# A change to a kernel

A Trainium2 kernel in raw Bass. Each change is traced through the code before it is run; then its result is given, and at the end why.

## The inputs

The reference program's inputs, by name, type and shape:

~~~text
L0_attn_x: float32 [16, 512, 128]
L0_attn_W_q: float32 [128, 128]
L0_attn_b_q: float32 [128]
L0_attn_W_k: float32 [128, 128]
L0_attn_b_k: float32 [128]
L0_attn_W_v: float32 [128, 128]
L0_attn_b_v: float32 [128]
L0_attn_W_o: float32 [128, 128]
L0_attn_b_o: float32 [128]
L0_attn_rel_k_table: float32 [5, 8]
L0_attn_rel_v_table: float32 [5, 8]
L0_ffn_router_w: float32 [8, 128]
L0_ffn_router_bias: float32 [8]
L0_ffn_sw1: float32 [128, 256]
L0_ffn_sw3: float32 [128, 256]
L0_ffn_sw2: float32 [256, 128]
L0_ffn_ew1: float32 [8, 128, 128]
L0_ffn_ew2: float32 [8, 128, 128]
~~~

## The kernel

This version passes the check below. Parts that the changes do not touch are left out, as marked.

~~~python
from contextlib import ExitStack
import numpy as np
import concourse.bass as bass
from concourse import mybir
F32 = mybir.dt.float32
F16 = mybir.dt.float16
BF16 = mybir.dt.bfloat16
U32 = mybir.dt.uint32
ALU = mybir.AluOpType
ACT = mybir.ActivationFunctionType
AX = mybir.AxisListType
P = 128
NSEQ, SEQ = 16, 512
NT = SEQ // P
H, D = 16, 8
NPAIR, NGRP = H // 2, H // 4
# ... lines 17 to 21 left out
STACK = TERMS * D
M_ROW = P - 2
PBUF = 4
NE, HR, HS = 8, 128, 256
NC = HS // P
DIAG = P + 1
WIDTH = [SEQ - P * kt for kt in range(NT)]
# ... lines 29 to 36 stand in the diff
WIDE_ORDER = [what for _, what in sorted([(AT[w], w) for w in ("v", "oT", "xT", "oproj", "qk")]
# ... lines 38 to 44 stand in the diff
        self.F, self.A, self.B, self.C = self._on(t0).values()
        self.f, self.a, self.b, self.c = t0, t0 - 1, t0 - 2, t0 - 3
    @staticmethod
    def _on(t):
        return {stage: 0 <= t - lag < NSEQ for lag, stage in enumerate("FABC")}
    def seq(self, s0):
        return s0 if self.u is None else self.u * 2 + s0
    def at(self, count, rate):
        return count if self.u is None else self.u * (2 * rate) + count
    def _uses(self, order, what):
        before = sum(self._on(t)[STAGE[w]] for t in range(self.t0) for w in order)
# ... lines 56 to 58 left out
    def wide(self, what):
        n = self._uses(WIDE_ORDER, what)
        return self.at(n, len(WIDE_ORDER)), n % 2
    def wide_before(self, what):
        n = self._uses(WIDE_ORDER, what) // 2
        return n if self.u is None else self.u * len(WIDE_ORDER) + n
# ... lines 65 to 72 left out
class Ffn:
    def __init__(self, s0, u=None):
        self.s0, self.u = s0, u
    def seq(self, s0):
        return s0 if self.u is None else self.u * 2 + s0
    def at(self, extra, rate):
        n = rate * self.s0 + extra
        return n if self.u is None else self.u * (2 * rate) + n
# ... lines 81 to 94 left out
class Own:
# ... lines 96 to 102 left out
        self.st = st
# ... lines 104 to 112 left out
        self.st, self.first = Step(0, f.u), self.n
# ... lines 114 to 116 left out
    def mark(self, ins):
        ins.then_inc(self.sem, 1)
        self.n += 1
    def settle(self, apart=None):
        self.eng.wait_ge(self.sem, self.st.at(self.n, self.per_step))
        if apart is not None:
            self.eng.sem_inc(apart, 1)
def need(eng, sem, value):
    if not isinstance(value, int) or value > 0:
        eng.wait_ge(sem, value)
def wait_apart(eng, sem, value, passed):
    need(eng, sem, value)
    eng.sem_inc(passed, 1)
def block_kernel(nc, x, W_q, b_q, W_k, b_k, W_v, b_v, W_o, b_o, rel_k, rel_v,
                 router_w, router_bias, sw1, sw3, sw2, ew1, ew2, out):
    ctx = ExitStack()
    with ctx:
        def sb(name, shape, dt=F32):
            return ctx.enter_context(nc.sbuf_tensor(name, shape, dt))
        def sem(name):
            return ctx.enter_context(nc.semaphore(name))
# ... lines 138 to 148 left out
        wo = sb("wo", [P, P])
        rwT = sb("rwT", [P, NE])
        bq = sb("bq", [P, 1])
        bk_in = sb("bk_in", [P, 1])
# ... lines 153 to 161 stand in the diff
        xr = sb("xr", [P, NSEQ, SEQ])
        xnT_dram = nc.dram_tensor("xnT_dram", [NSEQ, P, SEQ], F32, kind="Internal").ap()
        logit = sb("logit", [P, NSEQ, NT * NE])
        st1 = sb("st1", [P, NT, 6])
        mv1 = sb("mv1", [P, NT, 2])
        var1 = sb("var1", [P, NT])
        rs1 = sb("rs1", [P, NT])
        xn = sb("xn", [P, NT, P])
        xnT = sb("xnT", [P, 1 + SEQ])
        qf = sb("qf", [P, SEQ])
        kf = sb("kf", [P, SEQ])
# ... lines 173 to 176 left out
        e0 = sb("e0", [P, SEQ])
        e1 = sb("e1", [P, SEQ])
        s_rows = sb("s_rows", [64, SEQ])
        s_tok = sb("s_tok", [P, 2, NT, H])
# ... lines 181 to 186 left out
        v_near = sb("v_near", [P, 2, NT, P])
# ... lines 188 to 190 left out
        vp = [sb(f"vp{i}", [P, NT, H, 32]) for i in range(2)]
# ... lines 192 to 199 left out
        oT = sb("oT", [P, SEQ])
        y = sb("y", [P, NT, P])
        st2 = sb("st2", [P, NT, 6])
        mv2 = sb("mv2", [P, NT, 2])
        var2 = sb("var2", [P, NT])
        rs2 = sb("rs2", [P, NT])
        z = y
        st3 = sb("st3", [P, NT, 6])
        mv3 = sb("mv3", [P, NT, 2])
        var3 = sb("var3", [P, NT])
        rs3 = sb("rs3", [P, NT])
        xn2 = y
# ... lines 212 to 242 left out
        f_tok = prob[2][:, 1, 0:SEQ]
        result = prob[0][:, 1, 0:SEQ]
        ps_exp = [ctx.enter_context(nc.psum_tensor(f"ps_exp{i}", [P, SEQ], F32)) for i in range(2)]
        ps_wide = [ctx.enter_context(nc.psum_tensor(f"ps_wide{i}", [P, 2, SEQ], F32)) for i in range(2)]
# ... lines 247 to 256 stand in the diff
        S = {n: sem(n) for n in names}
        x_loaded = [S["x_loaded0"], S["x_loaded1"], S["x_loaded2"]]
# ... lines 259 to 265 stand in the diff
        def split_heads(v):
            return v.rearrange("(hf p4 b d) -> b hf d p4", hf=2, b=2, d=D)
        passed = {n: S["passed_" + n] for n in ("sp", "pool", "dve", "pe")}
        block = ctx.enter_context(nc.Block())
        @block.sync
        def _(sp):
            def load(dst, src):
                sp.dma_start(dst, src, allow_slow_non_contiguous=True).then_inc(S["attn_loaded"], 16)
            sp.dma_start(xr[:, 0, :].rearrange("p (i d) -> p i d", i=NT), x_v[:, 0]).then_inc(x_loaded[0], 16)
            for dst, src in ((wq_in, W_q), (wk_in, W_k), (wv, W_v), (wo, W_o)):
                load(dst[:, :], src)
            load(rwT[:, :], router_w.rearrange("e d -> d e"))
            for dst, src in ((bq, b_q), (bk_in, b_k)):
                for c in range(4):
                    load(dst[32 * c:32 * c + 32, :], split_heads(src)[c // 2, c % 2])
            for r in range(3):
# ... lines 282 to 289 stand in the diff
            def stacks_out(st, s, half):
                par, prs = s % 2, slice(4 * half, 4 * half + 4)
                if st.u is None and s < 2:
                    sp.wait_ge(S["k_rows"], 4 * s + 4)
                    sp.wait_ge(S["q_rows"], s + 1)
                for stks, parts in (((qs[par], qs[par]), (qh, qh, ql, ql)), (ks[par], (kh, kl, kh, kl))):
                    for b, stk in enumerate(stks):
                        for r, part in enumerate(parts):
                            lo = 64 * b + D * r
                            src = 64 * b + 32 * half
                            sp.dma_start(stk[lo:lo + D, prs, :], part[src:src + 32, :]).then_inc(stacks[par][half], 16)
            def maxima_out(st, s, half):
                wait_apart(sp, S["misc_free"], st.misc(f"m{half}") + 1, passed["sp"])
                for b in range(2):
                    row = M_ROW + b
                    sp.dma_start(qs[s % 2][row:row + 1, 4 * half:4 * half + 4, :],
                                 mT[half][b:H // 2:2, :]).then_inc(mrow[half], 16)
            def step(st):
# ... lines 308 to 315 left out
                if st.t0 == NSEQ + 1:
                    sp.wait_ge(S["exp_full"], SLOTS * (NSEQ - 1))
                    for dst, src in ((sw1_s, sw1), (sw3_s, sw3), (sw2_s, sw2.rearrange("(c p) d -> p c d", p=P)),
                                     (ew1_s, ew1.rearrange("e d h -> d e h")), (ew2_s, ew2.rearrange("e h d -> h e d"))):
                        sp.dma_start(dst, src).then_inc(S["ffn_loaded"], 16)
                if st.F:
                    wait_apart(sp, S["qk_split"], st.at(2 * (st.f + 1), 2), passed["sp"])
# ... lines 323 to 326 left out
                if st.C:
                    wait_apart(sp, S["misc_free"], st.misc("xn2") + 1, passed["sp"])
                    sp.dma_start(xnT_dram[st.seq(st.c)], xn2T[:, :]).then_inc(S["xnT_stored"], 16)
# ... lines 330 to 333 left out
            sp.wait_ge(S["av_full"], NGRP * NSEQ)
            sp.wait_ge(S["xnT_stored"], 16 * NSEQ)
# ... lines 336 to 346 left out
        def _(pool):
# ... lines 348 to 369 left out
            for i in range(2):
                pool.memset(vp[i][:, :, :, :], 0.0).then_inc(S["pool_own"], 1)
            pool.wait_ge(S["pool_own"], 2)
            for i in range(2):
                pool.memset(vp[i][:, :, :, D:D + 1], 1.0).then_inc(S["const_ready"], 1)
            pool.wait_ge(S["const_ready"], N_POOL_CONST)
            for i in range(2):
                for b in range(2):
                    pool.memset(ks[i][b][:, :, :].bitcast(F32), 0.0).then_inc(S["k_rows"], 1)
                for b in range(2):
                    pool.wait_ge(S["k_rows"], 4 * i + 2 + b)
                    v = ks[i][b][96:P, :, :]
                    pool.affine_select(out=v, in_=v, compare_op=ALU.not_equal, fill=-M_UNIT, base=96 - M_ROW - b,
                                       pattern=[[0, NPAIR], [0, SEQ]], channel_multiplier=1).then_inc(S["k_rows"], 1)
                pool.wait_ge(S["k_rows"], 4 * i + 4)
# ... lines 385 to 389 left out
                pool.affine_select(out=sel_e[:, :, :], in_=sel_e[:, :, :], compare_op=ALU.not_equal, fill=1.0,
                                   base=-NE * r, pattern=[[-1, NE], [0, P]],
                                   channel_multiplier=1).then_inc(S["ffn_const"], 1)
            pool.wait_ge(S["ffn_const"], 6)
# ... lines 394 to 404 stand in the diff
                               st.at(2 * NPAIR * NT * st.b + 2 * NT * pr + 2 * kt + 2, 2 * NPAIR * NT), passed["pool"])
                    w = min(DIAG, WIDTH[kt])
                    v = prob[pr % PBUF][:, :, START[kt]:START[kt] + w]
                    pool.affine_select(out=v, in_=v, compare_op=ALU.is_ge, fill=0.0, base=-2,
                                       pattern=[[0, 2], [1, w]], channel_multiplier=-1).then_inc(S["p_masked"], 1)
# ... lines 410 to 416 stand in the diff
                cols = slice(half * 64, half * 64 + 64)
                for n in range(2):
                    a = v_near[:, n, :, cols].rearrange("p t (h d) -> p t h d", d=D)
                    o = pv_near[:, n, :, cols].rearrange("p t (h d) -> p t h d", d=D)
                    pb = p01[:, n, :, hs].unsqueeze(3).to_broadcast([P, NT, 8, D])
                    own.mark(pool.tensor_tensor(o, a, pb, ALU.mult))
                pool.tensor_tensor(p_near[s % 2][:, :, hs], p01[:, 0, :, hs], p01[:, 1, :, hs],
                                   ALU.add).then_inc(S["near_ready"], 1)
                own.settle()
                pool.tensor_tensor(near[s % 2][:, :, cols], pv_near[:, 0, :, cols], pv_near[:, 1, :, cols],
# ... lines 427 to 453 stand in the diff
            def end_of(f, seq, st0):
                wait_apart(pool, S["stats4"], f.at(st0 + 1, 1), passed["pool"])
                own2.mark(pool.tensor_scalar(var2[:, :], mv2[:, :, 1], 1.0, EPS, ALU.mult, ALU.add))
                own2.settle()
                pool.tensor_tensor(rs2[:, :], var2[:, :], neg_half[:, :], ALU.pow).then_inc(S["rstd4"], 1)
                pool.wait_ge(S["z4_ready"], f.at(st0 + 1, 1))
                need(pool, S["stored"], f.at(16 * st0, 16))
                pool.tensor_tensor(result, xr[:, seq, :], z[:, :, :].rearrange("p i d -> p (i d)"),
                                   ALU.add).then_inc(S["out_ready"], 1)
# ... lines 463 to 470 left out
        def _(act):
            def exp_unit(st, pr, n):
                i = 2 * NT * pr + n
                kt, b = n // 2, n % 2
                act.wait_ge(S["exp_full"], st.at(2 * NPAIR * NT * st.b + i + 1, 2 * NPAIR * NT))
# ... lines 476 to 478 left out
                act.activation(prob[pr % PBUF][:, b, START[kt]:START[kt] + w], ps_exp[b][:, 0:w], ACT.Exp,
                               scale=SCALE).then_inc(S["exp_done"], 1)
            def xT_out(st):
                n, unit = st.wide("xT")
                act.wait_ge(S["wide_full"], n + 1)
                act.copy(xnT[:, 1:1 + SEQ], ps_wide[unit][:, 0, :]).then_inc(wide_free[unit], 1)
            def qk_out(st):
                n, unit = st.wide("qk")
                act.wait_ge(S["wide_full"], n + 1)
                if st.t0 == 0:
                    act.wait_ge(S["const_ready"], N_CONST)
                if st.f > 0:
                    for half in range(2):
                        act.wait_ge(stacks[(st.f - 1) % 2][half], st.at(256 * ((st.f - 1) // 2 + 1), 128))
                    act.wait_ge(S["e_ready"], st.at(2 * st.f, 2))
                for i, (f, hi, bias) in enumerate(((qf, qh, bq), (kf, kh, bk))):
# ... lines 495 to 500 stand in the diff
                need(act, S["xnT_stored"], st.at(16 * st.c, 16))
                act.copy(oT[:, :], ps_wide[unit][:, 0, :]).then_inc(wide_free[unit], 1)
            def s_rows_out(st):
                act.wait_ge(S["misc_full"], st.misc("e_sums") + 1)
                act.copy(s_rows[:, :], ps_misc[0:64, :]).then_inc(S["misc_free"], 1)
            def av_out(st, s, g):
                act.wait_ge(S["av_full"], st.at(NGRP * s + g + 1, NGRP))
                act.copy(av_s[g % 2][:, :], ps_av[:, :]).then_inc(S["av_copied"], 1)
            def xn2T_out(st):
                act.wait_ge(S["misc_full"], st.misc("xn2") + 1)
                act.copy(xn2T[:, :], ps_misc[:, :]).then_inc(S["misc_free"], 1)
            def mT_out(st, s, half):
                act.wait_ge(S["misc_full"], st.misc(f"m{half}") + 1)
                if s > 0:
                    act.wait_ge(mrow[half], st.at(32 * s, 32))
                act.copy(mT[half][:, :], ps_misc[:, :].bitcast(F16)[0:H // 2, 0:SEQ]).then_inc(S["misc_free"], 1)
            def p_near_exp(st, s, half):
                act.wait_ge(S["d_ready"], st.at(2 * s + half + 1, 2))
                need(act, S["near_ready"], st.at(4 * (s - 1) + 2 * half + 2, 4))
                hs = slice(half * 8, half * 8 + 8)
                act.activation(p01[:, :, :, hs].rearrange("p n t h -> p (n t) h"),
                               d01[:, :, :, hs].rearrange("p n t h -> p (n t) h"), ACT.Exp,
                               scale=SCALE).then_inc(S["p_ready"], 1)
            def step(st):
                def exps(pr, units=range(2 * NT)):
# ... lines 526 to 566 stand in the diff
            act.wait_ge(S["misc_free"], Step(NSEQ + 2).misc("logits") + 1)
            act.activation(logit[:, :, :], logit[:, :, :], ACT.Exp, scale=-1.0).then_inc(S["logits_exp"], 1)
            def gateT_out(f, ahead):
                act.wait_ge(S["gateT_full"], f.at(ahead + 1, 1))
                act.copy(gateT[:, :], ps_misc[:, :].bitcast(BF16)[0:64, 0:SEQ]).then_inc(S["gateT_ready"], 1)
            def end_out(f, s):
                act.wait_ge(S["second_done"], f.at(len(UNITS) * (s + 1), len(UNITS)))
                act.copy(fT, ps_av[:, :]).then_inc(S["fT_ready"], 1)
            def ffn(f):
                if f.s0 == 0:
                    act.wait_ge(S["av_full"], NGRP * NSEQ)
                    gateT_out(f, 0)
                for i, (kind, k) in enumerate(UNITS):
                    if kind == "c":
# ... lines 581 to 583 left out
                        act.activation(tanh_u, ps_wide[1][:, 0, :], ACT.Tanh, scale=0.5).then_inc(S["act_ready"], 1)
# ... lines 585 to 596 left out
        def _(dve):
            own = Own(dve, S["dve_own"], CHAIN_DVE)
            def ready(ins):
                ins.then_inc(S["const_ready"], 1)
            for i in range(2):
                dve.memset(qs[i][:, :, :].bitcast(F32), 0.0).then_inc(S["q_rows"], 1)
            dve.wait_ge(S["attn_loaded"], 16 * N_ATTN_LOADS)
            dve.wait_ge(S["const_ready"], N_POOL_CONST)
            for dst, src in ((wq, wq_in), (wk, wk_in)):
                for b in range(2):
                    ready(dve.tensor_copy(dst[:, 64 * b:64 * b + 64].rearrange("p (hf d p4) -> p hf d p4", hf=2, d=D),
                                          src[:, :].rearrange("p (hf p4 b d) -> p b hf d p4", hf=2, b=2, d=D)[:, b]))
            ready(dve.tensor_reduce(head_sum[:, 0:H], head_sel[:, :, :, :].rearrange("p d pr b -> p (pr b) d"),
# ... lines 610 to 643 stand in the diff
                    for half in range(2):
# ... lines 645 to 671 stand in the diff
                dve.wait_ge(S["wide_full"], n + 1)
                dve.tensor_reduce(mx[:, qt, 2 * pr:2 * pr + 2], ps_wide[unit][:, :, 0:P * (qt + 1)], AX.X,
                                  ALU.max).then_inc(wide_free[unit], 1)
            def s_tok_out(st):
                dve.wait_ge(S["misc_full"], st.misc("s_tok") + 1)
                src = ps_misc[:, 0:NT * 64].rearrange("p (t n r) -> p n t r", t=NT, n=2)[:, :, :, 0:H]
                for n in range(2):
                    last = dve.tensor_copy(s_tok[:, n], src[:, n])
                    if n == 0:
                        own.mark(last)
                last.then_inc(S["misc_free"], 1)
                dve.wait_ge(S["misc_free"], st.misc("s_tok") + 1)
            def max_half(st, s, half):
                hs = slice(half * 8, half * 8 + 8)
                then = st if half == 0 else Step(st.t0 - 1, st.u)
                for i in (1, 2):
                    what = f"s{NPAIR * NT // 2 * (half + 1) - i}"
                    dve.wait_ge(wide_free[then.wide(what)[1]], then.wide_before(what) + 1)
# ... lines 690 to 694 left out
                dve.tensor_scalar(m16[:, :, hs], mx[:, :, hs], 1.0 / M_UNIT, None, ALU.mult).then_inc(S["m16_ready"], 1)
                dve.wait_ge(S["m16_ready"], st.at(2 * s + half + 1, 2))
# ... lines 697 to 701 left out
                last.then_inc(S["d_ready"], 1)
            def av_tok_out(st, s, g):
                dve.wait_ge(S["misc_full"], st.misc(f"av{g}") + 1)
                if g == 0:
                    dve.wait_ge(S["near_ready"], st.at(4 * s + 2, 4))
                if g == 2:
                    dve.wait_ge(S["near_ready"], st.at(4 * s + 4, 4))
                need(dve, S["o_ready"], st.at(NGRP * s + g, NGRP))
                v = ps_misc[:, :].rearrange("p (t j c) -> p t j c", t=NT, j=4)
                par = s % 2
                own.mark(dve.tensor_tensor(den[:, :, :], v[:, :, :, D], p_near[par][:, :, 4 * g:4 * g + 4], ALU.add))
                cols = slice(4 * g * D, 4 * g * D + 4 * D)
                dve.tensor_tensor(num[:, :, :, :], v[:, :, :, 0:D], near[par][:, :, cols].rearrange(
                    "p t (j d) -> p t j d", d=D), ALU.add).then_inc(S["misc_free"], 1)
                own.settle()
                own.mark(dve.reciprocal(rden[:, :, :], den[:, :, :]))
                own.settle()
                dve.wait_ge(S["misc_free"], st.misc(f"av{g}") + 1)
                dve.tensor_tensor(o_tok[:, :, cols].rearrange("p t (j d) -> p t j d", d=D), num[:, :, :, :],
                                  rden[:, :, :].unsqueeze(3).to_broadcast([P, NT, 4, D]),
                                  ALU.mult).then_inc(S["o_ready"], 1)
            def y_out(st):
                n, unit = st.wide("oproj")
# ... lines 725 to 742 stand in the diff
            def step(st):
                own.begin(st)
                def maxima(lo, hi):
                    if st.A:
                        for i in range(lo, hi):
# ... lines 748 to 790 stand in the diff
                own.end()
            steps(dve, step)
            own2 = Own(dve, S["dve_own2"], CHAIN_FFN)
            own2.st = Step(0)
            dve.wait_ge(S["logits_exp"], 1)
            own2.mark(dve.tensor_scalar(logit[:, :, :], logit[:, :, :], 1.0, None, ALU.add))
            own2.settle()
            own2.mark(dve.reciprocal(logit[:, :, :], logit[:, :, :]))
            own2.settle()
# ... lines 800 to 803 left out
            def gates(f, ahead):
# ... lines 805 to 836 left out
                dve.tensor_tensor(gate3[:, :, 2 * NE:3 * NE], gate_r[:, :, :], gate3[:, :, NE:2 * NE],
                                  ALU.subtract).then_inc(S["chosen_ready"], 1)
# ... lines 839 to 889 left out
        def _(pe):
            def wide(st, what):
                _, unit = st.wide(what)
                need(pe, wide_free[unit], st.wide_before(what))
                return ps_wide[unit]
# ... lines 895 to 897 left out
            def exp_unit(st, pr, n):
# ... lines 899 to 902 left out
                if n == 0 and pr % 4 == 0:
                    pe.wait_ge(mrow[pr // 4], st.at(32 * (st.b + 1), 32))
                w = WIDTH[kt]
                pe.matmul(ps_exp[b][:, 0:w], ks[par][b][:, pr, P * kt:P * kt + P], qs[par][:, pr, P * kt:SEQ],
                          start=True, stop=True).then_inc(S["exp_full"], 1)
            def s_unit(st, i):
                pr, qt = i // NT, i % NT
                par = st.a % 2
                if qt == 0 and pr % 4 == 0:
                    pe.wait_ge(stacks[par][pr // 4], st.at(256 * (st.a // 2 + 1), 128))
                if i == 0 and st.a < 2:
                    pe.wait_ge(S["k_rows"], 4 * st.a + 4)
                    pe.wait_ge(S["q_rows"], st.a + 1)
# ... lines 916 to 924 left out
                last.then_inc(S["wide_full"], 1)
            def av_part(st, s, g, kt):
                par = s % 2
                n = NPAIR * NT * s
                pe.wait_ge(S["p_masked"], st.at(n + NT * (2 * g + 1) + kt + 1, NPAIR * NT))
# ... lines 930 to 936 stand in the diff
                    last = pe.matmul(ps_av[32 * j:32 * j + 32, P * kt:SEQ], vp[par][:, kt, 4 * g + j, :],
                                     prob[pr % PBUF][:, b, START[kt]:START[kt] + w],
                                     start=(kt == 0), stop=(kt == NT - 1))
                if kt == NT - 1:
                    last.then_inc(S["av_full"], 1)
            def transposes(dst, src, unit, done):
                for i in range(NT):
                    last = pe.transpose(dst(i), src(i), unit)
                last.then_inc(done, 1)
            def x_transpose(st):
                u = wide(st, "xT")
                pe.wait_ge(S["xn_ready"], st.at(st.f + 1, 1))
                transposes(lambda i: u[:, 0, i * P:i * P + P], lambda i: xn[:, i, :], ident[:, :], S["wide_full"])
            def qk(st):
                u = wide(st, "qk")
                pe.wait_ge(wide_free[st.wide("xT")[1]], st.wide_before("xT") + 1)
                pe.matmul(u[:, 0, :], wq[:, :], xnT[:, 1:1 + SEQ], start=True, stop=True)
                pe.matmul(u[:, 1, :], wk[:, :], xnT[:, 1:1 + SEQ], start=True, stop=True).then_inc(S["wide_full"], 1)
            def values(st):
# ... lines 956 to 960 left out
                last.then_inc(S["wide_full"], 1)
            def o_transpose(st):
                u = wide(st, "oT")
                pe.wait_ge(S["o_ready"], st.at(NGRP * (st.c + 1), NGRP))
                transposes(lambda i: u[:, 0, i * P:i * P + P], lambda i: o_tok[:, i, :], ident[:, :], S["wide_full"])
            def o_proj(st):
                u = wide(st, "oproj")
                pe.wait_ge(wide_free[st.wide("oT")[1]], st.wide_before("oT") + 1)
                for i in range(NT):
                    last = pe.matmul(u[:, 0, i * P:i * P + P], oT[:, i * P:i * P + P], wo[:, :], start=True, stop=True)
                last.then_inc(S["wide_full"], 1)
            def e_sums(st):
                m = misc(st, "e_sums")
                pe.wait_ge(S["e_ready"], st.at(2 * (st.a + 1), 2))
                pe.matmul(m[0:32, :], head_sum[:, :], e0[:, :], start=True, stop=True)
                pe.matmul(m[32:64, :], head_sum[:, :], e1[:, :], start=True, stop=True).then_inc(S["misc_full"], 1)
# ... lines 977 to 981 left out
            def m_transpose(st, s, half):
                m = misc(st, f"m{half}")[:, :].bitcast(F16)
                pe.wait_ge(S["m16_ready"], st.at(2 * s + half + 1, 2))
                transposes(lambda i: m[0:H // 2, i * P:i * P + P], lambda i: m16[:, i, half * 8:half * 8 + 8],
                           ident16[:, :], S["misc_full"])
            def av_transpose(st, s, g):
                m = misc(st, f"av{g}")
                pe.wait_ge(S["av_copied"], st.at(NGRP * s + g + 1, NGRP))
                transposes(lambda i: m[:, i * P:i * P + P], lambda i: av_s[g % 2][:, i * P:i * P + P],
                           ident[:, :], S["misc_full"])
            def xn2_transpose(st):
                m = misc(st, "xn2")
                pe.wait_ge(S["xn2_ready"], st.at(st.c + 1, 1))
                transposes(lambda i: m[:, i * P:i * P + P], lambda i: xn2[:, i, :], ident[:, :], S["misc_full"])
            def logits(st):
# ... lines 997 to 1000 left out
                last.then_inc(S["misc_full"], 1)
            def step(st):
# ... lines 1003 to 1010 left out
                for slot in range(SLOTS):
                    pr, n = slot // (2 * NT), slot % (2 * NT)
                    if st.B:
                        exp_unit(st, pr, n)
                    for what, use in uses.items():
                        if AT[what] == slot and here[STAGE[what]]:
                            use()
                    if n % 4 == 1:
                        kt = pr % 2 * 2 + n // 4
                        if pr >= 2 and st.B:
                            av_part(st, st.b, pr // 2 - 1, kt)
                        if pr < 2 and st.C:
                            av_part(st, st.c, NGRP - 1, kt)
# ... lines 1024 to 1029 stand in the diff
                need(pe, S["f_tok_ready"], f.at(ahead - 1, 1))
                pe.sem_inc(passed["pe"], 1)
                m = ps_misc[:, :].bitcast(BF16)
                for i in range(NT):
                    last = pe.transpose(m[0:64, i * P:i * P + P], gate3[:, i, :], identb[:, :])
                last.then_inc(S["gateT_full"], 1)
            def first(f, i):
# ... lines 1037 to 1042 left out
                if kind == "c":
# ... lines 1044 to 1047 left out
                    pe.matmul(ps_wide[1][:, 1, :], sw3_s[:, cols], xe, start=True, stop=True).then_inc(S["front_full"], 1)
# ... lines 1049 to 1104 left out
~~~

## The check

Each version is built for the chip and then run in the instruction-level simulator with its race detector on. The run must end, and the outputs must be finite and agree with the reference within bounds. A version can fail by a data race, a semaphore race, a deadlock, NaN or inf, wrong values, a read of memory that it has not written, or a refusal by the build. The simulator fills memory that was never written with NaN and refuses most reads of bytes that still belong to an earlier tile.

## Change 1, to the kernel above

~~~diff
--- before.py
+++ after.py
@@ -29,8 +29,8 @@
 START = [sum(WIDTH[:kt]) for kt in range(NT)]
 PCOLS = sum(WIDTH)
 SLOTS = NPAIR * NT * 2
-AT = {"av2": 2, "e_sums": 4, "m1": 6, "s_tok": 14, "av3": 18, "v": 22, "oT": 24, "xT": 26, "oproj": 29,
-      "qk": 32, "av0": 34, "m0": 42, "av1": 50, "xn2": 54, "logits": 60}
+AT = {"av2": 2, "e_sums": 6, "m1": 10, "s_tok": 14, "av3": 18, "v": 20, "xT": 24, "oT": 28, "oproj": 32,
+      "qk": 36, "av0": 38, "m0": 42, "av1": 52, "xn2": 57, "logits": 61}
 STAGE = {"av2": "C", "e_sums": "A", "m1": "B", "s_tok": "A", "av3": "C", "v": "A", "oT": "C", "xT": "F",
          "oproj": "C", "qk": "F", "av0": "B", "m0": "A", "av1": "B", "xn2": "C", "logits": "C"}
 STAGE.update({f"s{i}": "A" for i in range(NPAIR * NT)})
@@ -38,7 +38,7 @@
                                          + [(2 * i + 1.5, f"s{i}") for i in range(NPAIR * NT)])]
 MISC_ORDER = sorted((w for w in AT if w not in WIDE_ORDER), key=AT.get)
 LOOP0, LOOP_STEPS = 3, NSEQ - 4 - (NSEQ - 4) % 2
-CHAIN_DVE, CHAIN_POOL = 48, 7
+CHAIN_DVE, CHAIN_POOL = 37, 14
 class Step:
     def __init__(self, t0, u=None):
         self.t0, self.u = t0, u
@@ -153,9 +153,12 @@
         rk = sb("rk", [P, 3])
         bk = sb("bk", [P, 1])
         dk = sb("dk", [P, 2])
-        bv_in = sb("bv_in", [P, P])
+        bv_col = sb("bv_col", [P, 1])
+        rv0_col = sb("rv0_col", [P, 1])
+        bias_v = sb("bias_v", [P, P])
         rv = sb("rv", [P, 3, D])
-        bv = sb("bv", [P, 3, P])
+        dv = sb("dv", [P, 2, P])
+        bo_in = sb("bo_in", [P, P])
         bo = sb("bo", [P, P])
         rb = sb("rb", [P, NE])
         neg_half = sb("neg_half", [P, NT])
@@ -247,10 +250,10 @@
         ps_av = ctx.enter_context(nc.psum_tensor("ps_av", [P, SEQ], F32))
         ps_misc = ctx.enter_context(nc.psum_tensor("ps_misc", [P, SEQ], F32))
         names = """attn_loaded const_made const_ready x_loaded0 x_loaded1 x_loaded2 dve_own pool_own wide_full wide_free0 wide_free1
-            misc_full misc_free stats1 rstd1 xn_ready qk_ready qk_split e_ready
-            stacks00 stacks01 stacks10 stacks11 v_ready near_ready k_rows q_rows m16_ready mrow0 mrow1 d_ready p_ready
-            exp_full exp_done p_masked av_full av_copied o_ready stats2 rstd2 z_ready
-            x1_ready stats3 rstd3 xn2_ready xnT_stored
+            misc_full misc_free stats1 xn_ready qk_ready qk_split e_ready
+            stacks00 stacks01 stacks10 stacks11 v_ready near_ready bias_full bias_ready k_rows q_rows m16_ready mrow0 mrow1 d_ready p_ready
+            exp_full exp_done p_masked av_full av_copied o_ready stats2
+            x1_ready stats3 xn2_ready xnT_stored
             ffn_loaded ffn_const attn_over xe_loaded0 xe_loaded1 logits_exp chosen_ready gateT_full gateT_ready front_full
             uv_full tanh_ready act_ready hidden_ready uv_free gates_full second_done fT_ready f_tok_full f_tok_ready
             passed_sp passed_pool passed_dve passed_pe stats4 rstd4 z4_ready out_ready stored dve_own2 pool_own2""".split()
@@ -259,7 +262,7 @@
         stacks = [[S[f"stacks{par}{half}"] for half in range(2)] for par in range(2)]
         mrow = [S["mrow0"], S["mrow1"]]
         wide_free = [S["wide_free0"], S["wide_free1"]]
-        N_ATTN_LOADS = 4 + 1 + 8 + 12 + 4
+        N_ATTN_LOADS = 4 + 1 + 8 + 12 + 4 + H
         N_CONST_MADE, N_POOL_CONST, N_CONST = 9, 8, 8 + 10
         x_v = x.rearrange("b (i p) d -> p b i d", p=P)
         out_v = out.rearrange("b (i p) d -> p b i d", p=P)
@@ -282,8 +285,10 @@
                 for lo in range(0, P, 32):
                     load(rk[lo:lo + 32, r:r + 1],
                          rel_k[r, :].rearrange("(d o) -> d o", o=1).to_broadcast([D, NPAIR // 2]))
-            load(bv_in[:, :], b_v.partition_broadcast(P))
-            load(bo[:, :], b_o.partition_broadcast(P))
+            load(bv_col[:, :], b_v.rearrange("(d o) -> d o", o=1))
+            for h in range(H):
+                load(rv0_col[D * h:D * h + D, :], rel_v[0, :].rearrange("(d o) -> d o", o=1))
+            load(bo_in[:, :], b_o.partition_broadcast(P))
             load(rv[:, :, :], rel_v[0:3, :].partition_broadcast(P))
             load(rb[:, :], router_bias.partition_broadcast(P))
             sp.dma_start(xr[:, 1, :].rearrange("p (i d) -> p i d", i=NT), x_v[:, 1]).then_inc(x_loaded[1], 16)
@@ -394,11 +399,16 @@
             pool.tensor_copy(iota_f[:, :], iota_i[:, :]).then_inc(S["ffn_const"], 1)
             own = Own(pool, S["pool_own"], CHAIN_POOL)
             own.n = 2
-            def rstd(st, seq, mv, var, rs, got, done):
+            def normalise(st, seq, dst, src, mv, var, rs, got):
                 wait_apart(pool, S[got], st.at(seq + 1, 1), passed["pool"])
                 own.mark(pool.tensor_scalar(var[:, :], mv[:, :, 1], 1.0, EPS, ALU.mult, ALU.add))
+                own.mark(pool.tensor_tensor(dst, src, mv[:, :, 0:1].to_broadcast([P, NT, P]), ALU.subtract))
                 own.settle()
-                pool.tensor_tensor(rs[:, :], var[:, :], neg_half[:, :], ALU.pow).then_inc(S[done], 1)
+                own.mark(pool.tensor_tensor(rs[:, :], var[:, :], neg_half[:, :], ALU.pow))
+                own.settle()
+                return pool.tensor_tensor(dst, dst, rs[:, :].unsqueeze(2).to_broadcast([P, NT, P]), ALU.mult)
+            def tiles(v):
+                return v.rearrange("p (t c) -> p t c", t=NT)
             def mask_pair(st, pr):
                 for kt in range(NT):
                     wait_apart(pool, S["exp_done"],
@@ -410,7 +420,6 @@
             def near_half(st, s, half):
                 pool.wait_ge(S["p_ready"], st.at(2 * s + half + 1, 2))
                 if half == 0:
-                    pool.wait_ge(S["v_ready"], st.at(2 * (s + 1), 2))
                     pool.wait_ge(wide_free[st.wide("v")[1]], st.wide_before("v") + 1)
                     need(pool, S["o_ready"], st.at(NGRP * (s - 1), NGRP))
                 hs = slice(half * 8, half * 8 + 8)
@@ -427,27 +436,33 @@
                                    ALU.add).then_inc(S["near_ready"], 1)
             def step(st):
                 own.begin(st)
+                if st.B:
+                    near_half(st, st.b, 1)
+                    mask_pair(st, 0)
                 if st.F:
-                    rstd(st, st.f, mv1, var1, rs1, "stats1", "rstd1")
-                if st.B:
-                    near_half(st, st.b, 1)
-                    for pr in range(4):
+                    normalise(st, st.f, xn[:, :, :], tiles(xr[:, st.seq(st.f), :]), mv1, var1, rs1,
+                              "stats1").then_inc(S["xn_ready"], 1)
+                if st.B:
+                    for pr in (1, 2, 3):
                         mask_pair(st, pr)
                 if st.C:
-                    rstd(st, st.c, mv2, var2, rs2, "stats2", "rstd2")
-                    pool.wait_ge(S["z_ready"], st.at(st.c + 1, 1))
+                    own.mark(normalise(st, st.c, y[:, :, :], y[:, :, :], mv2, var2, rs2, "stats2"))
+                    own.settle()
                     xv = xr[:, st.seq(st.c), :]
-                    pool.tensor_tensor(xv, xv, z[:, :, :].rearrange("p i d -> p (i d)"),
+                    pool.tensor_tensor(xv, xv, y[:, :, :].rearrange("p i d -> p (i d)"),
                                        ALU.add).then_inc(S["x1_ready"], 1)
                 if st.B:
                     mask_pair(st, 4)
-                if st.C:
-                    rstd(st, st.c, mv3, var3, rs3, "stats3", "rstd3")
                 if st.A:
                     near_half(st, st.a, 0)
                 if st.B:
-                    for pr in (5, 6, 7):
-                        mask_pair(st, pr)
+                    mask_pair(st, 5)
+                if st.C:
+                    normalise(st, st.c, xn2[:, :, :], tiles(xr[:, st.seq(st.c), :]), mv3, var3, rs3,
+                              "stats3").then_inc(S["xn2_ready"], 1)
+                if st.B:
+                    mask_pair(st, 6)
+                    mask_pair(st, 7)
                 own.end()
             steps(pool, step)
             own2 = Own(pool, S["pool_own2"], 1)
@@ -495,6 +510,12 @@
                     act.activation(f[:, :], ps_wide[unit][:, i, :], ACT.Identity, bias=bias[:, :]).then_inc(S["qk_ready"], 1)
                     last = act.activation(hi[:, :], ps_wide[unit][:, i, :], ACT.Identity, bias=bias[:, :])
                     last.then_inc(S["qk_ready"] if i == 0 else wide_free[unit], 1)
+            def v_out(st):
+                n, unit = st.wide("v")
+                act.wait_ge(S["wide_full"], n + 1)
+                need(act, S["av_full"], st.at(NGRP * (st.a - 1), NGRP))
+                act.copy(vp[st.a % 2][:, :, :, 0:D].rearrange("p t h d -> p (t h) d"),
+                         ps_wide[unit][:, 0, :].rearrange("p (c d) -> p c d", d=D)).then_inc(S["v_ready"], 1)
             def oT_out(st):
                 n, unit = st.wide("oT")
                 act.wait_ge(S["wide_full"], n + 1)
@@ -526,41 +547,48 @@
                     if st.B:
                         for n in units:
                             exp_unit(st, pr, n)
-                exps(0, range(6))
+                exps(0, range(3))
+                if st.B:
+                    p_near_exp(st, st.b, 1)
+                exps(0, range(3, 7))
                 if st.A:
                     s_rows_out(st)
-                exps(0, range(6, 2 * NT))
+                exps(0, range(7, 2 * NT))
+                exps(1, range(3))
                 if st.B:
                     mT_out(st, st.b, 1)
-                    p_near_exp(st, st.b, 1)
-                exps(1)
+                exps(1, range(3, 2 * NT))
                 if st.C:
                     av_out(st, st.c, 3)
-                exps(2)
-                exps(3, range(2))
-                if st.C:
-                    oT_out(st)
-                exps(3, range(2, 4))
+                exps(2, range(5))
+                if st.A:
+                    v_out(st)
+                exps(2, range(5, 2 * NT))
+                exps(3, range(1))
                 if st.F:
                     xT_out(st)
-                exps(3, range(4, 2 * NT))
+                exps(3, range(1, 5))
+                if st.C:
+                    oT_out(st)
+                exps(3, range(5, 2 * NT))
                 if st.B:
                     av_out(st, st.b, 0)
-                exps(4, range(2))
+                exps(4, range(5))
                 if st.F:
                     qk_out(st)
-                exps(4, range(2, 2 * NT))
-                exps(5, range(4))
+                exps(4, range(5, 2 * NT))
+                exps(5, range(3))
                 if st.A:
                     mT_out(st, st.a, 0)
                     p_near_exp(st, st.a, 0)
-                exps(5, range(4, 2 * NT))
+                exps(5, range(3, 2 * NT))
                 if st.B:
                     av_out(st, st.b, 1)
                 exps(6)
+                exps(7, range(2))
                 if st.C:
                     xn2T_out(st)
-                exps(7)
+                exps(7, range(2, 2 * NT))
                 if st.B:
                     av_out(st, st.b, 2)
             steps(act, step)
@@ -610,34 +638,38 @@
                                     AX.X, ALU.add))
             ready(dve.tensor_tensor(bk[:, :], bk_in[:, :], rk[:, 0:1], ALU.add))
             ready(dve.tensor_scalar(dk[:, :], rk[:, 1:3], rk[:, 0:1], None, ALU.subtract))
-            for i in range(3):
-                ready(dve.tensor_tensor(bv[:, i, :].rearrange("p (h d) -> p h d", d=D),
-                                          bv_in[:, :].rearrange("p (h d) -> p h d", d=D),
-                                          rv[:, i, :].unsqueeze(1).to_broadcast([P, H, D]), ALU.add))
+            for i in range(2):
+                ready(dve.tensor_tensor(dv[:, i, :].rearrange("p (h d) -> p h d", d=D),
+                                        rv[:, i + 1, :].unsqueeze(1).to_broadcast([P, H, D]),
+                                        rv[:, 0, :].unsqueeze(1).to_broadcast([P, H, D]), ALU.subtract))
+            ready(dve.tensor_tensor(bias_v[:, :], bv_col[:, :].to_broadcast([P, P]),
+                                    rv0_col[:, :].to_broadcast([P, P]), ALU.add))
             dve.wait_ge(S["const_ready"], N_CONST)
-            def stats(src, st_, mv):
+            dve.wait_ge(S["bias_full"], 1)
+            dve.tensor_tensor(bo[:, :], ps_av[:, 0:P], bo_in[:, :], ALU.add).then_inc(S["bias_ready"], 1)
+            dve.wait_ge(S["bias_ready"], 1)
+            def bn(src, st_):
                 for i in range(NT):
                     own.mark(dve.bn_stats(st_[:, i, :], src[:, i * P:i * P + P]))
+            def aggregate(st_, mv, done):
                 own.settle(passed["dve"])
                 for i in range(NT):
                     last = dve.bn_aggr(mv[:, i, :], st_[:, i, :])
                     if i < NT - 1:
                         own.mark(last)
-                return last
-            def normalise(dst, src, mv, rs):
-                for i in range(NT):
-                    last = dve.tensor_scalar(dst[:, i, :], src[:, i * P:i * P + P], mv[:, i, 0:1], rs[:, i:i + 1],
-                                             ALU.subtract, ALU.mult)
-                    if i < NT - 1:
-                        own.mark(last)
-                return last
-            def ln1(st):
-                xv = xr[:, st.seq(st.f), :]
+                last.then_inc(S[done], 1)
+            def ln1_bn(st):
                 dve.wait_ge(x_loaded[min(st.t0, 2)], 16)
-                stats(xv, st1, mv1).then_inc(S["stats1"], 1)
-                dve.wait_ge(S["rstd1"], st.at(st.f + 1, 1))
-                normalise(xn, xv, mv1, rs1).then_inc(S["xn_ready"], 1)
-            def split_and_near(st):
+                need(dve, S["xn_ready"], st.at(st.f, 1))
+                bn(xr[:, st.seq(st.f), :], st1)
+            def near_products(st):
+                dve.wait_ge(S["qk_ready"], st.at(3 * (st.f + 1), 3))
+                dve.wait_ge(wide_free[st.wide("qk")[1]], st.wide_before("qk") + 1)
+                dve.scalar_tensor_tensor(e0[:, :], kf[:, :], dk[:, 1:2], qf[:, :], ALU.add,
+                                         ALU.mult).then_inc(S["e_ready"], 1)
+                dve.scalar_tensor_tensor(e1[:, 1:SEQ], kf[:, 0:SEQ - 1], dk[:, 0:1], qf[:, 1:SEQ], ALU.add,
+                                         ALU.mult).then_inc(S["e_ready"], 1)
+            def split(st):
                 dve.wait_ge(S["qk_ready"], st.at(3 * (st.f + 1), 3))
                 dve.wait_ge(wide_free[st.wide("qk")[1]], st.wide_before("qk") + 1)
                 if st.f > 0:
@@ -645,27 +677,18 @@
                         dve.wait_ge(stacks[(st.f - 1) % 2][half], st.at(256 * ((st.f - 1) // 2 + 1), 128))
                 dve.tensor_tensor(ql[:, :], qf[:, :], qh[:, :], ALU.subtract).then_inc(S["qk_split"], 1)
                 dve.tensor_tensor(kl[:, :], kf[:, :], kh[:, :], ALU.subtract).then_inc(S["qk_split"], 1)
-                dve.scalar_tensor_tensor(e0[:, :], kf[:, :], dk[:, 1:2], qf[:, :], ALU.add,
-                                         ALU.mult).then_inc(S["e_ready"], 1)
-                dve.scalar_tensor_tensor(e1[:, 1:SEQ], kf[:, 0:SEQ - 1], dk[:, 0:1], qf[:, 1:SEQ], ALU.add,
-                                         ALU.mult).then_inc(S["e_ready"], 1)
             def values_out(st):
                 n, unit = st.wide("v")
                 dve.wait_ge(S["wide_full"], n + 1)
-                need(dve, S["av_full"], st.at(NGRP * (st.a - 1), NGRP))
                 need(dve, S["near_ready"], st.at(4 * st.a, 4))
-                pv = ps_wide[unit][:, 0, :].rearrange("p (t c) -> p t c", t=NT)
-                ph = ps_wide[unit][:, 0, :].rearrange("p (t h d) -> p t h d", t=NT, d=D)
-                for t in range(NT):
-                    last = dve.tensor_tensor(vp[st.a % 2][:, t, :, 0:D], ph[:, t], bv[:, 0, :].rearrange(
-                        "p (h d) -> p h d", d=D), ALU.add)
-                    if t < NT - 1:
+                for i in (1, 0):
+                    if i == 0:
+                        dve.wait_ge(S["v_ready"], st.at(st.a + 1, 1))
+                    last = dve.tensor_tensor(v_near[:, i], ps_wide[unit][:, i, :].rearrange("p (t c) -> p t c", t=NT),
+                                             dv[:, 1 - i, :].unsqueeze(1).to_broadcast([P, NT, P]), ALU.add)
+                    if i == 1:
                         own.mark(last)
-                last.then_inc(S["v_ready"], 1)
-                bc = [bv[:, i, :].unsqueeze(1).to_broadcast([P, NT, P]) for i in range(3)]
-                dve.tensor_tensor(v_near[:, 0], pv, bc[2], ALU.add).then_inc(S["v_ready"], 1)
-                dve.tensor_tensor(v_near[:, 1], ps_wide[unit][:, 1, :].rearrange("p (t c) -> p t c", t=NT), bc[1],
-                                  ALU.add).then_inc(wide_free[unit], 1)
+                last.then_inc(wide_free[unit], 1)
             def s_max(st, i):
                 pr, qt = i // NT, i % NT
                 n, unit = st.wide(f"s{i}")
@@ -725,18 +748,13 @@
                 dve.wait_ge(S["wide_full"], n + 1)
                 dve.tensor_tensor(y[:, :, :], ps_wide[unit][:, 0, :].rearrange("p (t c) -> p t c", t=NT),
                                   bo[:, :].unsqueeze(1).to_broadcast([P, NT, P]), ALU.add).then_inc(wide_free[unit], 1)
+            def y_bn(st):
+                _, unit = st.wide("oproj")
                 dve.wait_ge(wide_free[unit], st.wide_before("oproj") + 1)
-                stats(y[:, :, :].rearrange("p t c -> p (t c)"), st2, mv2).then_inc(S["stats2"], 1)
-            def z_out(st):
-                dve.wait_ge(S["rstd2"], st.at(st.c + 1, 1))
-                need(dve, S["x1_ready"], st.at(st.c, 1))
-                normalise(z, y[:, :, :].rearrange("p t c -> p (t c)"), mv2, rs2).then_inc(S["z_ready"], 1)
-            def x1_stats(st):
+                bn(y[:, :, :].rearrange("p t c -> p (t c)"), st2)
+            def x1_bn(st):
                 dve.wait_ge(S["x1_ready"], st.at(st.c + 1, 1))
-                stats(xr[:, st.seq(st.c), :], st3, mv3).then_inc(S["stats3"], 1)
-            def xn2_out(st):
-                dve.wait_ge(S["rstd3"], st.at(st.c + 1, 1))
-                normalise(xn2, xr[:, st.seq(st.c), :], mv3, rs3).then_inc(S["xn2_ready"], 1)
+                bn(xr[:, st.seq(st.c), :], st3)
             def logits_out(st):
                 dve.wait_ge(S["misc_full"], st.misc("logits") + 1)
                 dve.tensor_copy(logit[:, st.seq(st.c), :], ps_misc[:, 0:NT * NE]).then_inc(S["misc_free"], 1)
@@ -748,43 +766,54 @@
                             s_max(st, i)
                 if st.B:
                     max_half(st, st.b, 1)
-                maxima(0, 2)
+                maxima(0, 1)
                 if st.C:
                     av_tok_out(st, st.c, 2)
+                maxima(1, 3)
                 if st.F:
-                    ln1(st)
-                maxima(2, 7)
+                    ln1_bn(st)
+                maxima(3, 4)
+                if st.F:
+                    aggregate(st1, mv1, "stats1")
+                maxima(4, 8)
                 if st.A:
                     s_tok_out(st)
-                maxima(7, 9)
-                if st.C:
-                    av_tok_out(st, st.c, 3)
-                maxima(9, 11)
+                maxima(8, 10)
                 if st.A:
                     values_out(st)
-                maxima(11, 14)
+                maxima(10, 11)
+                if st.C:
+                    av_tok_out(st, st.c, 3)
+                maxima(11, 16)
                 if st.C:
                     y_out(st)
-                maxima(14, 17)
+                maxima(16, 17)
+                if st.C:
+                    y_bn(st)
+                maxima(17, 18)
+                if st.C:
+                    aggregate(st2, mv2, "stats2")
                 if st.A:
                     max_half(st, st.a, 0)
+                maxima(18, 20)
                 if st.B:
                     av_tok_out(st, st.b, 0)
-                if st.C:
-                    z_out(st)
-                maxima(17, 18)
+                maxima(20, 21)
                 if st.F:
-                    split_and_near(st)
-                maxima(18, 20)
-                if st.C:
-                    x1_stats(st)
-                maxima(20, 23)
-                if st.C:
-                    xn2_out(st)
-                maxima(23, 25)
+                    split(st)
+                maxima(21, 23)
+                if st.F:
+                    near_products(st)
+                maxima(23, 24)
+                if st.C:
+                    x1_bn(st)
+                maxima(24, 25)
+                if st.C:
+                    aggregate(st3, mv3, "stats3")
+                maxima(25, 27)
                 if st.B:
                     av_tok_out(st, st.b, 1)
-                maxima(25, 31)
+                maxima(27, 31)
                 if st.C:
                     logits_out(st)
                 maxima(31, 32)
@@ -930,7 +959,7 @@
                 if kt == 0:
                     need(pe, S["av_copied"], st.at(NGRP * s + g, NGRP))
                     if g == 0:
-                        pe.wait_ge(S["v_ready"], st.at(2 * s + 1, 2))
+                        pe.wait_ge(S["v_ready"], st.at(s + 1, 1))
                 w = WIDTH[kt]
                 for j in range(4):
                     pr, b = 2 * g + j // 2, j % 2
@@ -1024,6 +1053,8 @@
                     if st.A and n % 2 == 1:
                         s_unit(st, slot // 2)
             pe.wait_ge(S["const_ready"], N_CONST)
+            pe.matmul(ps_av[:, 0:P], bias_v[:, :], wo[:, :], start=True, stop=True).then_inc(S["bias_full"], 1)
+            pe.wait_ge(S["bias_ready"], 1)
             steps(pe, step)
             def gate_transpose(f, ahead):
                 pe.wait_ge(S["chosen_ready"], f.at(ahead + 1, 1))
~~~

### Trace

1. Hunks in order.
- `AT`: slots moved. v 22→20, xT 26→24, oT 24→28, oproj 29→32, qk 32→36, e_sums 6, m1 10, av0 38, av1 52, xn2 57, logits 61.
- `CHAIN_DVE` 48→37, `CHAIN_POOL` 7→14.
- SBUF: `bv_in`, `bv` out; `bv_col`, `rv0_col`, `bias_v`, `dv`, `bo_in` in.
- Semaphores: `rstd1/2/3`, `z_ready` out; `bias_full`, `bias_ready` in.
- SP: loads and `N_ATTN_LOADS` (+H).
- Pool: `rstd` becomes `normalise`, writing xn, y, xn2. `near_half` loses its `v_ready` wait. Step reordered.
- ACT: new `v_out` writes vp. Step reordered.
- DVE: constants, bo sum, split `bn`/`aggregate`, `values_out` on two banks, step reordered.
- PE: `v_ready` rate 1; bias matmul in ps_av.

2. Counts. Loads: 4 + 1 + 8 + 12, then bv_col 1, rv0_col 16, bo_in, rv, rb = 45, equal to `4+1+8+12+4+H`. DVE constants: 4 + head_sum + bk + dk + 2 dv + bias_v = 10, so `N_CONST` 18 holds.

3. Chains. Old DVE visible marks: stats 3·7=21, normalise 3·3=9, values 3, s_tok 1, av_tok 4·2=8, total 42, so the two max halves hold 6. New: 21+1+1+8+6 = 37. Pool old: 3 + 2·2 = 7. New: 3·3, one for z, 4 for near = 14. Both constants agree. The bodies of `begin` and `end` are left out.

4. Space. Removed 512+1536 bytes per partition; added 512+1024+512+8. Growth is about 8 bytes before padding, and the total cannot be formed. Two fewer semaphores.

5. Is the bias algebra right? Far V lacks b_v+rel_v[0]. `v_near[:, i]` adds `dv[:, 1-i]`: i=0 gives rv2−rv0, i=1 gives rv1−rv0, matching old bc[2] and bc[1] minus bv[0]. After division by den the weights sum to 1, so the missing constant passes through W_o as (b_v+rv0)·W_o. The matmul gives out[m,n] = Σp bias_v[p,m]·wo[p,n], the same row on every partition. Head order is natural: head 4g+j = 2pr+b, and rv0_col repeats per 8 rows. The values agree.

6. Bias ordering. PE waits `const_ready` 18, which needs all DVE constants, themselves after `attn_loaded`, so bias_v and wo are ready. DVE waits `bias_full`, reads ps_av (one PSUM input) and signals; PE waits `bias_ready` before `steps`. No cycle, no bank conflict. A later group starts with `start=(kt == 0)` over columns 0:SEQ.

7. V path. ACT reads bank 0 of the unit; DVE i=1 reads bank 1, a separate bank. Could DVE i=0 meet ACT on bank 0? `dve.wait_ge(S["v_ready"], st.at(st.a + 1, 1))` stands before it. wide_free is signalled by that last DVE op, so PE cannot overwrite early. vp reuse: `av_full` ≥ 4(a−1) means a−2 is finished. v_near reuse: `near_ready` ≥ 4a. vp's memsets: ACT waited N_CONST at t0=0.

8. Removed Pool wait on `v_ready`. Both v_near halves now precede the wide_free increment on the VectorE queue, which the Trainium skill's PSUM page calls strict FIFO. The wait on wide_before("v")+1 covers both. PE needs vp only: s+1 at rate 1 matches one increment per sequence; in the loop 2u + count.

9. Pool `normalise` hazards. RAW: var and centred dst are marked and settled before pow; rs is settled before the multiply. rs1 rewrite at f+1: stats1(f+1) follows `need(dve, S["xn_ready"], st.at(st.f, 1))`, so the old multiply is finished; f=0 skips, f=1 waits 1. The same wait protects st1 and mv1.

10. Does Pool overwrite xn while PE still transposes it? From f=0 to f=1, DVE `split` waited for qk_ready and qk's wide_free, whose ACT reader waited for a wide_full after xT. In middle steps DVE also passes s-unit wide_full counts after xT. stats1 carries this to Pool.

11. y. `y_bn` waits oproj's wide_free (RAW on y). `aggregate` settles the four bn_stats, then signals stats2; Pool then subtracts in place. z is marked and settled before the x1 add. Writing xn2 (= y) follows stats3, which follows DVE's x1_ready wait, so the x1 add has read y. The next `y_out` follows DVE's `logits_out` of the previous C step; PE reached those logits after the xn2 transposes, themselves after xn2_ready. This also covers st2, st3, mv2, mv3, rs3. At t=18, logits of c=14 came at t=17.

12. Wide order: s9, v, s10, s11, xT, s12, s13, oT, s14, s15, oproj, s16, s17, qk. DVE takes s8, s9, v, s10, ..., s15, y, s16, s17: consistent. ACT takes v after exp 20, xT after 24, oT after 28, qk after 36: each PE use stands just after its exp of that slot. 37 uses per step, 74 per loop body, keeps unit parity.

13. Misc order is unchanged. e_sums at 6 needs av2 freed by DVE after s0. m1 at 10 needs s_rows_out after exp 6. s_tok at 14 needs mT_out after exp 10. av0 at 38 needs av3 freed after s10 and av_out(b,0) after exp 31. m0 at 42 needs av0 freed after s19 (slot 39) and max_half(a,0) before s18. av1 at 52 needs av_out after exp 47. xn2 at 57 needs av1 freed after s26 (slot 53). logits at 61 needs xn2T_out after exp 57, and DVE reads them after s30, issued later in that slot.

14. Can Pool's long waits stall PE? av_part slot 17 needs pair 1 masked, after stats1 (after s3, slot 7). Slot 33 needs pair 3, before any C work. Slot 49 needs pair 5: before it stand stats2 (after s17, slot 35) and near_half(a,0), fed by ACT after exp 42. stats3 comes after s24, issued at slot 49 behind pair 5's mask, and Pool waits for it only after mask 5. That order is the tight one and it closes: xn2 at 57 follows. o_transpose at 28 needs av_tok(c,3) after s10, slot 21.

15. `split` before `near_products` keeps ACT's `e_ready` ≥ 2f wait covering both readers of qf and kf. SP's qk_split is fed by split. e0/e1 reuse follows e_sums at slot 6.

16. Operands. Pool touches SBUF only. ACT copies [P,64,8] from PSUM to a strided [P,64,8] fp32 view; t and h merge in vp. The old DVE helpers used `own`, whereas the FFN uses `own2`; their absence from the left-out FFN lines cannot be checked.

17. Weighing. No traced access is left unordered and no cycle appears. The riskiest new access is Pool's in-place write of xn and y; it is closed by `need(dve, S["xn_ready"], ...)` with the DVE waits behind stats1, and by the settle before stats2. Remaining doubt lies in left-out waits and aliases. The version is expected to pass.

Verdict before the run: it passes the check (chance of passing: 82 in 100).

### Result

The version passed the check.

## Why change 1 passed

A near version failed with a data race:

~~~text
PsumBankConflict: PSUM bank conflict (core 0): Activation READ(ps_wide0) and the earlier DVE READ(ps_wide0) both use PSUM bank 2, partitions 0-31, and nothing orders them: the earlier instruction is DVE instruction #46 and engine Activation is only synchronized with DVE instructions through #44.
Prior Instruction I-3431 : DVE TensorTensor wait:S[wide_full]>=13 out=[dt.float32@v_near_set:[[1024, 128], [1, 512]]] in=[dt.float32@ps_wide0_set:[[1024, 128], [1, 512]], dt.float32@dv_set+128:[[256, 128], [0, 4], [1, 128]]] op=AluOpType.add  update:S[dve_own]++1
[cut]
~~~

From that version to this one:

~~~diff
--- before.py
+++ after.py
@@ -682,10 +682,10 @@
                 dve.wait_ge(S["wide_full"], n + 1)
                 need(dve, S["near_ready"], st.at(4 * st.a, 4))
-                for i in range(2):
-                    if i == 1:
+                for i in (1, 0):
+                    if i == 0:
                         dve.wait_ge(S["v_ready"], st.at(st.a + 1, 1))
                     last = dve.tensor_tensor(v_near[:, i], ps_wide[unit][:, i, :].rearrange("p (t c) -> p t c", t=NT),
                                              dv[:, 1 - i, :].unsqueeze(1).to_broadcast([P, NT, P]), ALU.add)
-                    if i == 0:
+                    if i == 1:
                         own.mark(last)
                 last.then_inc(wide_free[unit], 1)
~~~

The riskiest point is the V result. Before the change VectorE alone read it; now ScalarE's `v_out` copies `ps_wide[unit][:, 0, :]` while VectorE's `values_out` reads both banks of the same unit, and both start on `wide_full`. The rule comes from the message and from the PSUM page of the Trainium skill: two engines on one bank and quadrant conflict even when both only read.

`for i in (1, 0)` makes VectorE read bank half 1 first, which ScalarE's `v_out` never touches. Before half 0 stands `dve.wait_ge(S["v_ready"], st.at(st.a + 1, 1))`, and `v_ready` is raised by the ScalarE copy itself. `v_out` waits for nothing that `values_out` produces, so no cycle arises. The last VectorE read raises `wide_free[unit]`, so TensorE cannot refill the unit while either reader is busy.

The near version ran `for i in range(2)` with the wait only at `i == 1`. Its half 0 read, I-3431, waited only for `wide_full` >= 13 and updated `dve_own`. That count belongs to the first sequence, where `need` skips the `near_ready` wait because its value is 0. The message names it on `ps_wide0`, bank 2, against an Activation read of the same bank with nothing between them. The Activation instruction is cut from the message; it is likely the `v_out` copy. The wait there guarded the half that needed no guard.

On a chip. No chip run of this version is shown, and a pass in the simulator leaves that open.

The trace in hindsight. The forecast was right. Step 7 decided it: it placed ScalarE on bank half 0, VectorE's first read on the other half, and found the `v_ready` wait before half 0, exactly what the near run shows to be needed. Recounted: 45 loads, 10 VectorE constants, chains 37 and 14, 37 wide uses per step, and 8 more bytes per partition all hold. The closing step called the in-place writes of xn and y the riskiest access; the near run points to the V banks instead. Step 3's six marks for the max halves and step 16's remark on the FFN part rest on left-out lines; in the simulator the pass settles both, as well as the left-out bodies of `begin` and `end`.

To carry over. When a PSUM result that one engine used to read is split between two engines, list which bank each instruction reads and check that the wait stands before the read of the shared bank, read against read included.
